# A change to a kernel

A Trainium2 kernel in Tile for eight cores. Each change is traced through the code before it is run; then its result is given, and at the end why.

## The inputs

From the reference program:

~~~python
kernel_name = 'mk_adaln_d1_jaxref_r8_930825'
~~~

The reference program's inputs, by name, type and shape, before any split over the cores:

~~~text
L0_attn_hidden_states: bfloat16 [1, 1024, 512]
L0_attn_wq: bfloat16 [512, 512]
L0_attn_bq: bfloat16 [512]
L0_attn_wk: bfloat16 [512, 512]
L0_attn_bk: bfloat16 [512]
L0_attn_wv: bfloat16 [512, 512]
L0_attn_bv: bfloat16 [512]
L0_attn_wl: bfloat16 [512, 512]
L0_attn_bl: bfloat16 [512]
L0_ffn_gate: bfloat16 [8, 16]
L0_ffn_kernel: bfloat16 [512, 512]
L0_ffn_bias: bfloat16 [512]
L0_ffn_lora_A: bfloat16 [16, 32, 512]
L0_ffn_lora_B: bfloat16 [16, 512, 32]
L0_ffn_lora_A_shared: bfloat16 [32, 512]
L0_ffn_lora_B_shared: bfloat16 [512, 32]
L0_c: bfloat16 [1, 512]
L0_wmod: bfloat16 [512, 3072]
~~~

## The kernel

This version passes the check below.

~~~python
from concourse import bass, mybir, libnrt
from concourse.libnrt import CoreAddress, get_dma_mask_from_physical, logical_to_physical_core_id
BF = mybir.dt.bfloat16
F32 = mybir.dt.float32
ALU = mybir.AluOpType
ACTF = mybir.ActivationFunctionType
AX = mybir.AxisListType
GROUPS = [list(range(8))]
MESH = ("core_a", "core_b", "hbm")
def input_shard_spec():
    return {
        "L0_attn_hidden_states": (None, MESH, None),
        "L0_ffn_gate": (MESH, None),
        "L0_wmod": (None, MESH),
    }
def kernel(tc, ins, outs):
    ins = {k: v[tuple(slice(None) for _ in v.shape)] for k, v in ins.items()}
    with (
        tc.sbuf_pool(name="sb", bufs=1) as sb,
        tc.psum_pool(name="pw", bufs=2) as pw,
        tc.psum_pool(name="pq", bufs=2) as pq,
        tc.psum_pool(name="ps", bufs=2) as ps,
        tc.psum_pool(name="pm", bufs=1) as pm,
        tc.psum_pool(name="pf", bufs=1) as pf,
        tc.manual_schedule(),
    ):
        body(tc, ins, outs[0], sb, pw, pq, ps, pm, pf)
def body(tc, ins, out, sb, pw, pq, ps, pm, pf):
    nc = tc.nc
    V, S, G, PE, SP = nc.vector, nc.scalar, nc.gpsimd, nc.tensor, nc.sync
    tags = {id(pw): "w", id(pq): "q", id(ps): "s", id(pm): "m"}
    qd = [slice(r * 32, (r + 1) * 32) for r in range(4)]
    def t(shape, dt, name):
        return sb.tile(shape, dt, name=name)
    def psum(pool, shape, dt, name):
        return pool.tile(shape, dt, name=name, tag=tags[id(pool)])
    one = nc.const_aps.tensor(1.0, [128, 512], BF)
    S.preload_act_table_set("natural_log_exp_and_others")
    x = t([128, 512], BF, "x")
    c4 = t([128, 4], BF, "c4")
    wm = t([128, 4, 384], BF, "wm")
    w = {n: [t([128, 2, 512], BF, f"w{n}{h}") for h in range(2)] for n in "kqv"}
    kern = t([128, 4, 512], BF, "kern")
    la = t([128, 4, 512], BF, "la")
    lb = t([128, 64, 32], BF, "lb")
    lbs = t([128, 4, 32], BF, "lbs")
    gbc = t([128, 16], BF, "gbc")
    acat = t([64, 512], BF, "acat")
    brow = {n: t([1, 512], BF, "b" + n) for n in "kqvf"}
    def load_w(eng, n, h):
        src = ins["L0_attn_w" + n].rearrange("(c p) i -> p c i", p=128)
        return eng.dma_start(out=w[n][h][:], in_=src[:, 2 * h:2 * h + 2])
    SP.dma_start(out=c4[:], in_=ins["L0_c"][0].rearrange("(p k) -> p k", p=128))
    SP.dma_start(out=wm[:], in_=ins["L0_wmod"].rearrange("(p k) c -> p k c", p=128))
    SP.dma_start(out=x[:], in_=ins["L0_attn_hidden_states"][0])
    load_w(SP, "k", 0)
    load_w(SP, "k", 1)
    load_w(SP, "q", 0)
    wps = pf.tile([128, 256], F32, name="wps")
    def fill(n):
        for _ in range(n):
            PE.matmul(wps[:], one[:, 0:128], one[:, 0:256], start=True, stop=True)
    fill(15)
    ident = t([128, 128], BF, "ident")
    G.memset(ident[:], 0.0)
    G.affine_select(out=ident[:], in_=ident[:], compare_op=ALU.not_equal, fill=1.0, base=0,
                    pattern=[[-1, 128]], channel_multiplier=1)
    qp = t([128, 32, 32], BF, "qp")
    kp = t([128, 32, 32], BF, "kp")
    eps = t([128, 1], F32, "eps")
    nmean = t([128, 1], BF, "nmean")
    V.memset(eps[:], 1e-5)
    V.memset(nmean[:], -1.0 / 512)
    V.memset(kp[:, :, 16:32], 0.0)
    V.memset(qp[:, :, 16:32], 0.0)
    vbd0 = t([128, 2304], BF, "vbd")
    vbd = vbd0[:].rearrange("p (s r t) -> p s r t", s=32, r=4)
    V.memset(vbd0[:].bitcast(F32), 0.0)
    kbd0 = t([128, 4096], BF, "kbd")
    kbd = kbd0[:].rearrange("p (s r t) -> p s r t", s=32, r=4)
    e4 = t([128, 4], F32, "e4")
    s4 = t([128, 4, 2], BF, "s4")
    S.activation(e4[:], c4[:], ACTF.Exp, scale=-1.0)
    S.dma_start(out=brow["k"][:], in_=ins["L0_attn_bk"][None, :])
    S.dma_start(out=gbc[:], in_=ins["L0_ffn_gate"].to_broadcast([128, 16]))
    S.dma_start(out=brow["q"][:], in_=ins["L0_attn_bq"][None, :])
    V.tensor_scalar(e4[:], e4[:], 1.0, None, ALU.add)
    V.reciprocal(e4[:], e4[:])
    V.tensor_tensor(e4[:], e4[:], c4[:], ALU.mult)
    V.tensor_copy(s4[:, :, 0], e4[:])
    V.tensor_tensor(s4[:, :, 1], e4[:], s4[:, :, 0], ALU.subtract)
    mrow_p = [psum(p, [128, 128], F32, "mrow_p") for p in (pm, ps, ps)]
    for k in range(4):
        for c in range(3):
            PE.matmul(mrow_p[c][c * 32:c * 32 + 2], s4[:, k], wm[:, k, c * 128:(c + 1) * 128], start=k == 0, stop=k == 3)
    mrow = t([2, 384], BF, "mrow")
    for c in range(3):
        mrow_i = S.copy(mrow[:, c * 128:(c + 1) * 128], mrow_p[c][c * 32:c * 32 + 2])
    fill(3)
    mall = t([2, 8, 384], BF, "mall")
    i32 = t([128, 32], F32, "i32")
    i8 = t([128, 8], F32, "i8")
    m4 = t([128, 4], F32, "m4")
    m16 = t([128, 16], F32, "m16")
    V.tensor_reduce(i32[:], ident[:].rearrange("p (r q) -> p q r", q=32), AX.X, ALU.add)
    V.tensor_reduce(m4[:], ident[:].rearrange("p (r q) -> p r q", q=32), AX.X, ALU.add)
    V.tensor_reduce(m16[:], ident[:].rearrange("p (n g) -> p n g", g=8), AX.X, ALU.add)
    def stats(src, name):
        st = t([128, 6], F32, "st" + name)
        mv = t([128, 2], F32, "mv" + name)
        rstd = t([128, 1], F32, "rstd" + name)
        V.bn_stats(st[:], src)
        V.bn_aggr(mv[:], st[:])
        S.activation(rstd[:], mv[:, 1:2], ACTF.Ln, bias=eps[:])
        S.activation(rstd[:], rstd[:], ACTF.Exp, scale=-0.5)
        return mv, rstd
    with tc.collective(replica_groups=GROUPS, shared_outs=[mall[:]], sems=1) as cc:
        (rs,) = cc.sems
        inc = cc.remote_dma_broadcast_einops(mall[:], mrow[:], remote_sem=rs, repeat="R p c -> S p R c")
        mv1, rstd1 = stats(x[:], "1")
        cc.wait_inc(rs, inc, acquire=[mall[:]])
    mflat = mall[:].rearrange("p r c -> p (r c)")
    G.memset(kbd0[:].bitcast(F32), 0.0)
    sync = mybir.DependencyInfo(mybir.DependencyClass.Sync, mybir.DependencyReason.DATA)
    dma = load_w(SP, "q", 1)
    tc.add_manual_dep(dma.ins, mrow_i.ins.name, sync, reason="let the exchange go first")
    load_w(SP, "v", 0)
    load_w(SP, "v", 1)
    SP.dma_start(out=brow["v"][:], in_=ins["L0_attn_bv"][None, :])
    SP.dma_start(out=la[:], in_=ins["L0_ffn_lora_A"].rearrange("n r i -> (n r) i").rearrange("(k p) i -> p k i", p=128))
    SP.dma_start(out=kern[:], in_=ins["L0_ffn_kernel"].rearrange("(k p) o -> p k o", p=128))
    SP.dma_start(out=lb[:], in_=ins["L0_ffn_lora_B"].rearrange("n (g o) r -> (n g) o r", g=8))
    pn = t([128, 4], F32, "pn")
    pg = t([128, 1], F32, "pg")
    tmp = t([128, 4, 4], F32, "tmp")
    tmp2 = t([128, 16], F32, "tmp2")
    gsel = t([128, 4, 32], BF, "gsel")
    gsel2 = t([128, 8], BF, "gsel2")
    xh = t([128, 512], BF, "xh")
    V.tensor_reduce(i8[:], ident[:].rearrange("p (n g) -> p g n", g=8), AX.X, ALU.add)
    V.tensor_scalar(xh[:], x[:], mv1[:, 0:1], rstd1[:], ALU.subtract, ALU.mult)
    V.tensor_tensor(tmp[:], gbc[:].rearrange("p (k n) -> p k n", n=4), m4[:].unsqueeze(1).to_broadcast([128, 4, 4]), ALU.mult)
    V.tensor_tensor(tmp2[:], gbc[:], m16[:], ALU.mult)
    V.tensor_reduce(pn[:], tmp[:], AX.X, ALU.add)
    V.tensor_reduce(pg[:], tmp2[:], AX.X, ALU.add)
    for k in range(4):
        G.tensor_scalar(gsel[:, k], i32[:], pn[:, k:k + 1], None, ALU.mult)
    G.tensor_scalar(gsel2[:], i8[:], pg[:], None, ALU.mult)
    wT = {n: t([128, 4, 512], BF, "wT" + n) for n in "kqv"}
    def transpose_w(n, half, copy, kcs=(0, 1, 2, 3)):
        tp = psum(pw, [128, len(kcs), 2, 128], BF, "tp")
        for i, kc in enumerate(kcs):
            for o in range(2):
                PE.transpose(tp[:, i, o], w[n][half][:, o, kc * 128:(kc + 1) * 128], ident[:])
        dst = wT[n][:].rearrange("p k (h f) -> p k h f", h=2)[:, kcs[0]:kcs[-1] + 1, half]
        return copy(dst, tp[:].rearrange("p k o f -> p k (o f)"))
    transpose_w("k", 0, S.copy)
    fill(2)
    transpose_w("k", 1, V.tensor_copy)
    xt_p = [psum(ps, [128, 2, 128], BF, "xt_p") for _ in range(2)]
    for k in range(4):
        PE.transpose(xt_p[k // 2][:, k % 2], xh[:, k * 128:(k + 1) * 128], ident[:])
    cols_p0 = psum(pm, [128, 24], F32, "cols_p")
    cols_p = [cols_p0[:, 0:8], cols_p0[:, 8:24]]
    cols = t([128, 24], F32, "cols")
    def columns(p, js):
        for i, j in enumerate(js):
            for kc in range(4):
                o = j * 512 + kc * 128
                PE.matmul(p[:, i * 4 + kc:i * 4 + kc + 1], mflat[0:2, o:o + 128], one[0:2, 0:1], start=True, stop=True)
    columns(cols_p[0], (0, 1))
    V.tensor_copy(cols[:, 0:4], cols_p[0][:, 0:4])
    V.tensor_scalar(cols[:, 4:8], cols_p[0][:, 4:8], 1.0, None, ALU.add)
    transpose_w("q", 0, S.copy, (0, 1))
    transpose_w("q", 0, V.tensor_copy, (2, 3))
    class Half:
        def __init__(self, n, h):
            self.n, self.cs = n, slice(h * 256, (h + 1) * 256)
            self.p = psum(pq, [128, 256], F32, f"p{n}{h}")
            PE.matmul(self.p[:], one[0:1, 0:128], brow[n][:, self.cs], start=True, stop=False)
        def run(self, lhs, kcs=(0, 2, 1, 3)):
            for kc in kcs:
                PE.matmul(self.p[:], lhs[:, kc], wT[self.n][:, kc, self.cs], start=False, stop=kc == 3)
    kh = [Half("k", h) for h in range(2)]
    hT = t([128, 4, 128], BF, "hT")
    hTp = t([128, 4, 128], BF, "hTp")
    for k in (0, 1):
        V.tensor_scalar(hT[:, k], xt_p[0][:, k], cols[:, 4 + k:5 + k], cols[:, k:k + 1], ALU.mult, ALU.add)
    for k in (2, 3):
        S.activation(hT[:, k], xt_p[1][:, k - 2], ACTF.Identity, scale=cols[:, 4 + k:5 + k], bias=cols[:, k:k + 1])
    for k in (0, 2, 1, 3):
        G.tensor_copy(hTp[:, k].rearrange("p (c a r) -> p c a r", c=4, a=8),
                      hT[:, k].rearrange("p (r a c) -> p c a r", r=4, a=8))
    for r in range(4):
        G.memset(vbd[qd[r], :, r, 16], 1.0)
    G.dma_start(out=acat[32:64, :], in_=ins["L0_ffn_lora_A_shared"])
    G.dma_start(out=lbs[:], in_=ins["L0_ffn_lora_B_shared"].rearrange("(p j) r -> p j r", j=4))
    G.dma_start(out=brow["f"][:], in_=ins["L0_ffn_bias"][None, :])
    columns(cols_p[1], (2, 3, 4, 5))
    def heads(tile, h):
        return tile[:, h * 16:(h + 1) * 16, 0:16]
    def evac_heads(dst, half, h):
        S.copy(heads(dst, h), half.p[:].rearrange("p (h d) -> p h d", d=16))
    def block_transpose(dst, src, h):
        V.transpose(dst[:, :, h * 16:(h + 1) * 16].rearrange("p s h -> p h s"), src[:, h * 16:(h + 1) * 16])
    for h in range(2):
        kh[h].run(hT)
        evac_heads(kp, kh[h], h)
    V.tensor_copy(cols[:, 8:24], cols_p[1])
    graw = cols[:].rearrange("p (j k) -> p j k", k=4)[:, 2:6:3]
    sg = t([128, 2, 4], F32, "sg")
    ag = t([128, 2, 4], F32, "ag")
    gcol = t([128, 8], BF, "gcol")
    colb = t([128, 4], BF, "colb")
    V.tensor_scalar(sg[:], graw, 0.0, 0.5, ALU.is_ge, ALU.subtract)
    V.scalar_tensor_tensor(ag[:], graw, -1.0, graw, ALU.mult, ALU.max)
    V.scalar_tensor_tensor(gcol[:].rearrange("p (j k) -> p j k", k=4), ag[:], 0.25, sg[:], ALU.max, ALU.mult)
    V.tensor_copy(colb[:], cols[:, 12:16])
    V.tensor_scalar(cols[:, 16:20], cols[:, 16:20], 1.0, None, ALU.add)
    kT = t([128, 32, 32], BF, "kT")
    qT = t([128, 32, 32], BF, "qT")
    transpose_w("q", 1, V.tensor_copy, (0, 1))
    transpose_w("q", 1, S.copy, (2, 3))
    block_transpose(kT, kp, 0)
    block_transpose(kT, kp, 1)
    grow_p = psum(pm, [8, 128], BF, "grow_p")
    PE.transpose(grow_p[:], gcol[:], ident[:])
    grow = t([8, 128], BF, "grow")
    S.activation(grow[:], grow_p[:], ACTF.Copy, scale=2.0)
    def gate_rows(j, pool):
        gp = psum(pool, [128, 512], F32, "gp")
        for k in range(4):
            jk = j * 4 + k
            PE.matmul(gp[:, k * 128:(k + 1) * 128], ident[0:8, jk:jk + 1].to_broadcast([8, 128]), grow[:], start=True, stop=True)
        gt = t([128, 512], BF, f"gate{j}")
        S.copy(gt[:], gp[:])
        return gt
    gb = gate_rows(1, pm)
    qh = [Half("q", h) for h in range(2)]
    for h in range(2):
        qh[h].run(hT, (0, 1, 2, 3))
        evac_heads(qp, qh[h], h)
    V.tensor_copy(kbd[qd[0], :, 0, :], kT[qd[0]])
    V.tensor_copy(kbd[qd[1], :, 1, :], kT[qd[1]])
    G.tensor_copy(kbd[qd[3], :, 3, :], kT[qd[3]])
    S.copy(kbd[qd[2], :, 2, :], kT[qd[2]])
    block_transpose(qT, qp, 0)
    block_transpose(qT, qp, 1)
    kg = t([128, 4, 512], BF, "kg")
    for k in range(4):
        G.tensor_tensor(kg[:, k], kern[:, k], gb[:], ALU.mult)
    transpose_w("v", 0, S.copy)
    transpose_w("v", 1, S.copy)
    ga = gate_rows(0, ps)
    a_p = psum(pq, [32, 512], F32, "a_p")
    for k in range(4):
        PE.matmul(a_p[:], gsel[:, k], la[:, k], start=k == 0, stop=k == 3)
    S.copy(acat[0:32, :], a_p[:])
    fill(4)
    scs = []
    for b in range(2):
        sc = psum(ps, [128, 4, 4, 32], F32, "sc")
        for a in range(4):
            for c in range(4):
                s32 = (b * 4 + a) * 4 + c
                PE.matmul(sc[c * 32:(c + 1) * 32, a], qT[:, s32], kbd[:, s32], start=a == 0, stop=False,
                          skip_group_check=True)
        scs.append(sc)
    nms = []
    for b in range(2):
        nm = t([128, 16], BF, f"nm{b}")
        V.tensor_reduce(nm[:], scs[b][:].rearrange("p a r t -> p (a r) t"), AX.X, ALU.max, negate=True)
        nms.append(nm)
    Ps = []
    def softmax_exp(b):
        PE.matmul(scs[b][:].rearrange("p a r t -> p (a r) t"), ident[:], nms[b][:].unsqueeze(2).to_broadcast([128, 16, 32]),
                  start=False, stop=True, skip_group_check=True)
        P = t([128, 16, 32], BF, f"P{b}")
        S.activation(P[:], scs[b][:].rearrange("p a r t -> p (a r) t"), ACTF.Exp, scale=0.25)
        Ps.append(P)
    vs = t([128, 16, 32], BF, "vs")
    vh = [Half("v", h) for h in range(2)]
    vh[0].run(hTp)
    S.copy(vs[:, :, 0:16], vh[0].p[:].rearrange("p (t d) -> p d t", d=16))
    softmax_exp(0)
    vh[1].run(hTp)
    S.copy(vs[:, :, 16:32], vh[1].p[:].rearrange("p (t d) -> p d t", d=16))
    softmax_exp(1)
    bs_p = psum(pm, [32, 4, 128], BF, "bs_p")
    for j in range(4):
        PE.transpose(bs_p[:, j], lbs[:, j], ident[:])
    bcat = t([64, 512], BF, "bcat")
    S.copy(bcat[32:64, :].rearrange("r (p j) -> r j p", j=4), bs_p[:])
    bT_p = psum(pq, [128, 16, 8], F32, "bT_p")
    for g in range(16):
        PE.matmul(bT_p[:, g], lb[:, 4 * g:4 * g + 4], gsel2[:], start=True, stop=True)
    bv = bcat[0:32, :].rearrange("r (og g c) -> r c g og", og=8, c=4)
    for c in range(4):
        S.copy(bv[:, c], bT_p[qd[c]])
    aT_p = psum(pw, [128, 4, 64], BF, "aT_p")
    for k in range(4):
        PE.transpose(aT_p[:, k], acat[:, k * 128:(k + 1) * 128], ident[0:64, 0:64])
    aT = t([128, 4, 64], BF, "aT")
    S.copy(aT[:], aT_p[:])
    bg = t([1, 512], BF, "bg")
    V.tensor_tensor(bg[:], brow["f"][:], gb[0:1, :], ALU.mult)
    z_p = psum(pm, [128, 512], F32, "z_p")
    PE.matmul(z_p[:], one[0:1, 0:128], bg[:], start=True, stop=False)
    for k in range(4):
        PE.matmul(z_p[:], colb[:, k:k + 1].to_broadcast([128, 128]), kg[:, k], start=False, stop=False)
    p_p = psum(pq, [64, 1], F32, "p_p")
    for k in range(4):
        PE.matmul(p_p[:], aT[:, k], colb[:, k:k + 1], start=k == 0, stop=k == 3)
    pv = t([64, 1], BF, "pv")
    S.copy(pv[:], p_p[:])
    vT = t([128, 32, 16], BF, "vT")
    PT = t([128, 32, 32], BF, "PT")
    V.transpose(PT[:, 0:16], Ps[0][:])
    V.transpose(vT[:].rearrange("p s d -> p d s"), vs[:])
    G.tensor_copy(vbd[qd[3], :, 3, 0:16], vT[qd[3]])
    for r in range(3):
        V.tensor_copy(vbd[qd[r], :, r, 0:16], vT[qd[r]])
    V.transpose(PT[:, 16:32], Ps[1][:])
    V.tensor_tensor(bcat[:], bcat[:], gb[0:64, :], ALU.mult)
    gather = [t([128, 7, 256], BF, f"gather{h}") for h in range(2)]
    for h in range(2):
        G.memset(gather[h][:].rearrange("p a b -> p (a b)").bitcast(F32), 0.0)
    w2s = t([128, 4, 512], BF, "w2s")
    w2ps = []
    def merge(k, pool):
        w2p = psum(pool, [128, 512], F32, "w2p")
        PE.matmul(w2p[:], ident[:], kg[:, k], start=True, stop=False)
        PE.matmul(w2p[:], acat[:, k * 128:(k + 1) * 128], bcat[:], start=False, stop=True)
        S.activation(w2s[:, k], w2p[:], ACTF.Copy, scale=cols[:, 16 + k:17 + k])
    cps = []
    for b in range(2):
        cp = psum(pw, [128, 16, 17], F32, "cp")
        for a in range(4):
            for r in range(4):
                i = (b * 4 + a) * 4 + r
                PE.matmul(cp[r * 32:(r + 1) * 32, a * 4:(a + 1) * 4], PT[:, i], vbd[:, i, :, 0:17], start=True, stop=True,
                          skip_group_check=True)
        cps.append(cp)
    PE.matmul(z_p[:], pv[:].to_broadcast([64, 128]), bcat[:], start=False, stop=True)
    for k in range(4):
        merge(k, ps if k < 2 else pq)
    z = t([128, 512], BF, "z")
    S.copy(z[:], z_p[:])
    cx = t([128, 16, 32], BF, "cx")
    for b in range(2):
        ri = t([128, 16], F32, f"ri{b}")
        V.reciprocal(ri[:], cps[b][:, :, 16])
        V.tensor_tensor(cx[:, :, b * 16:(b + 1) * 16].rearrange("p d s -> p s d"), cps[b][:, :, 0:16],
                        ri[:].unsqueeze(2).to_broadcast([128, 16, 16]), ALU.mult)
    cT = t([128, 32, 16], BF, "cT")
    V.transpose(cT[:].rearrange("p h d -> p d h"), cx[:])
    u_p = psum(pm, [1, 512], F32, "u_p")
    for k in range(4):
        PE.matmul(u_p[:], one[:, 0:1], w2s[:, k], start=k == 0, stop=k == 3)
    u = t([1, 512], BF, "u")
    S.copy(u[:], u_p[:])
    cg = t([128, 512], BF, "cg")
    x2 = t([128, 512], BF, "x2")
    V.tensor_tensor(cg[:], cT[:].rearrange("p h d -> p (h d)"), ga[:], ALU.mult)
    V.tensor_tensor(x2[:], cg[:], x[:], ALU.add)
    xt2 = psum(pw, [128, 4, 128], BF, "xt2")
    for k in range(4):
        PE.transpose(xt2[:, k], x2[:, k * 128:(k + 1) * 128], ident[:])
    x2T = t([128, 4, 128], BF, "x2T")
    S.copy(x2T[:], xt2[:])
    mean_p = psum(pw, [1, 128], F32, "mean_p")
    for k in range(4):
        PE.matmul(mean_p[:], nmean[:], x2T[:, k], start=k == 0, stop=k == 3)
    mrow2 = t([1, 128], BF, "mrow2")
    S.copy(mrow2[:], mean_p[:])
    mv2, rstd2 = stats(x2[:], "2")
    x2z = t([128, 512], F32, "x2z")
    V.tensor_tensor(x2z[:], x2[:], z[:], ALU.add)
    mine = [t([128, 256], BF, f"mine{h}") for h in range(2)]
    fps = []
    for h in range(2):
        cs = slice(h * 256, (h + 1) * 256)
        f_p = psum(pq, [128, 256], F32, "f_p")
        for kc in range(4):
            PE.matmul(f_p[:], x2T[:, kc], w2s[:, kc, cs], start=kc == 0, stop=False)
        PE.matmul(f_p[:], mrow2[:], u[:, cs], start=False, stop=True)
        V.scalar_tensor_tensor(mine[h][:], f_p[:], rstd2[:], x2z[:, cs], ALU.mult, ALU.add)
    with tc.collective(replica_groups=GROUPS, shared_outs=[gather[0][:], gather[1][:]], sems=2) as cc:
        rs = cc.sems
        for arm in tc.SwitchCoreId(engines=[mybir.EngineType.Pool], n=128):
            rank = arm.logical % 8
            phys = [logical_to_physical_core_id(arm.logical - rank + r, 0) for r in range(8)]
            masks = [0] + [get_dma_mask_from_physical(phys[r], phys[0]) for r in range(1, 8)]
            if rank == 0:
                cc.wait_entry_barrier(synchronizes=[gather[0][:], gather[1][:]])
                for h in range(2):
                    cc.wait_inc(rs[h], sum(m.bit_count() for m in masks), acquire=[gather[h][:]])
            else:
                peer = CoreAddress.from_physical(phys[0])
                for h in range(2):
                    cc.remote_dma(gather[h][:, rank - 1], mine[h][:], remote_sem=rs[h], pid=peer.pnc,
                                  routing_id=peer.rid, dma_engine_mask=masks[rank])
    dst = out[0, 128:, :].rearrange("(r p) f -> p r f", p=128)
    for h in range(2):
        cs = slice(h * 256, (h + 1) * 256)
        S.dma_start(out=out[0, 0:128, cs], in_=mine[h][:])
        SP.dma_start(out=dst[:, :, cs], in_=gather[h][:])
~~~

## The check

Each version is built for the chip and then run in the instruction-level simulator with its race detector on. The run must end, and the outputs must be finite and agree with the reference within bounds. A version can fail by a data race, a semaphore race, a deadlock, NaN or inf, wrong values, a read of memory that it has not written, or a refusal by the build. The simulator fills memory that was never written with NaN and refuses most reads of bytes that still belong to an earlier tile. Tile gives a tile its slot at its first write; tiles of one tag take their slots in the order in which the code first writes them, while other ready work may be reordered; a deadlock over slots is found when the kernel is built.

## Change 1, to the kernel above

~~~diff
--- before.py
+++ after.py
@@ -1,3 +1,4 @@
+from contextlib import ExitStack
 from concourse import bass, mybir, libnrt
 from concourse.libnrt import CoreAddress, get_dma_mask_from_physical, logical_to_physical_core_id
 BF = mybir.dt.bfloat16
@@ -15,25 +16,19 @@
     }
 def kernel(tc, ins, outs):
     ins = {k: v[tuple(slice(None) for _ in v.shape)] for k, v in ins.items()}
-    with (
-        tc.sbuf_pool(name="sb", bufs=1) as sb,
-        tc.psum_pool(name="pw", bufs=2) as pw,
-        tc.psum_pool(name="pq", bufs=2) as pq,
-        tc.psum_pool(name="ps", bufs=2) as ps,
-        tc.psum_pool(name="pm", bufs=1) as pm,
-        tc.psum_pool(name="pf", bufs=1) as pf,
-        tc.manual_schedule(),
-    ):
-        body(tc, ins, outs[0], sb, pw, pq, ps, pm, pf)
-def body(tc, ins, out, sb, pw, pq, ps, pm, pf):
+    with ExitStack() as stack:
+        sb = stack.enter_context(tc.sbuf_pool(name="sb", bufs=1))
+        banks = {b: stack.enter_context(tc.psum_pool(name="bank" + b, bufs=1)) for b in "ABCDEFGH"}
+        stack.enter_context(tc.manual_schedule())
+        body(tc, ins, outs[0], sb, banks)
+def body(tc, ins, out, sb, banks):
     nc = tc.nc
     V, S, G, PE, SP = nc.vector, nc.scalar, nc.gpsimd, nc.tensor, nc.sync
-    tags = {id(pw): "w", id(pq): "q", id(ps): "s", id(pm): "m"}
     qd = [slice(r * 32, (r + 1) * 32) for r in range(4)]
     def t(shape, dt, name):
         return sb.tile(shape, dt, name=name)
-    def psum(pool, shape, dt, name):
-        return pool.tile(shape, dt, name=name, tag=tags[id(pool)])
+    def psum(bank, shape, dt, name):
+        return banks[bank].tile(shape, dt, name=name, tag=bank)
     one = nc.const_aps.tensor(1.0, [128, 512], BF)
     S.preload_act_table_set("natural_log_exp_and_others")
     x = t([128, 512], BF, "x")
@@ -47,16 +42,19 @@
     gbc = t([128, 16], BF, "gbc")
     acat = t([64, 512], BF, "acat")
     brow = {n: t([1, 512], BF, "b" + n) for n in "kqvf"}
-    def load_w(eng, n, h):
+    def load_w(n, h):
         src = ins["L0_attn_w" + n].rearrange("(c p) i -> p c i", p=128)
-        return eng.dma_start(out=w[n][h][:], in_=src[:, 2 * h:2 * h + 2])
+        return SP.dma_start(out=w[n][h][:], in_=src[:, 2 * h:2 * h + 2])
     SP.dma_start(out=c4[:], in_=ins["L0_c"][0].rearrange("(p k) -> p k", p=128))
     SP.dma_start(out=wm[:], in_=ins["L0_wmod"].rearrange("(p k) c -> p k c", p=128))
+    SP.dma_start(out=gbc[:], in_=ins["L0_ffn_gate"].to_broadcast([128, 16]))
     SP.dma_start(out=x[:], in_=ins["L0_attn_hidden_states"][0])
-    load_w(SP, "k", 0)
-    load_w(SP, "k", 1)
-    load_w(SP, "q", 0)
-    wps = pf.tile([128, 256], F32, name="wps")
+    load_w("k", 0)
+    load_w("k", 1)
+    load_w("q", 0)
+    SP.dma_start(out=brow["k"][:], in_=ins["L0_attn_bk"][None, :])
+    SP.dma_start(out=brow["q"][:], in_=ins["L0_attn_bq"][None, :])
+    wps = psum("F", [128, 256], F32, "wps")
     def fill(n):
         for _ in range(n):
             PE.matmul(wps[:], one[:, 0:128], one[:, 0:256], start=True, stop=True)
@@ -69,43 +67,42 @@
     kp = t([128, 32, 32], BF, "kp")
     eps = t([128, 1], F32, "eps")
     nmean = t([128, 1], BF, "nmean")
+    s4 = t([128, 4, 32], BF, "s4")
+    i32 = t([128, 32], F32, "i32")
+    i8 = t([128, 8], F32, "i8")
+    m4 = t([128, 4], F32, "m4")
+    m16 = t([128, 16], F32, "m16")
+    vbd0 = t([128, 2304], BF, "vbd")
+    vbd = vbd0[:].rearrange("p (s r t) -> p s r t", s=32, r=4)
+    kbd0 = t([128, 4096], BF, "kbd")
+    kbd = kbd0[:].rearrange("p (s r t) -> p s r t", s=32, r=4)
     V.memset(eps[:], 1e-5)
     V.memset(nmean[:], -1.0 / 512)
+    V.memset(s4[:], 0.0)
     V.memset(kp[:, :, 16:32], 0.0)
+    V.tensor_reduce(i32[:], ident[:].rearrange("p (r q) -> p q r", q=32), AX.X, ALU.add)
+    V.tensor_reduce(m4[:], ident[:].rearrange("p (r q) -> p r q", q=32), AX.X, ALU.add)
+    V.tensor_reduce(m16[:], ident[:].rearrange("p (n g) -> p n g", g=8), AX.X, ALU.add)
+    V.tensor_reduce(i8[:], ident[:].rearrange("p (n g) -> p g n", g=8), AX.X, ALU.add)
     V.memset(qp[:, :, 16:32], 0.0)
-    vbd0 = t([128, 2304], BF, "vbd")
-    vbd = vbd0[:].rearrange("p (s r t) -> p s r t", s=32, r=4)
-    V.memset(vbd0[:].bitcast(F32), 0.0)
-    kbd0 = t([128, 4096], BF, "kbd")
-    kbd = kbd0[:].rearrange("p (s r t) -> p s r t", s=32, r=4)
+    G.memset(vbd0[:].bitcast(F32), 0.0)
     e4 = t([128, 4], F32, "e4")
-    s4 = t([128, 4, 2], BF, "s4")
     S.activation(e4[:], c4[:], ACTF.Exp, scale=-1.0)
-    S.dma_start(out=brow["k"][:], in_=ins["L0_attn_bk"][None, :])
-    S.dma_start(out=gbc[:], in_=ins["L0_ffn_gate"].to_broadcast([128, 16]))
-    S.dma_start(out=brow["q"][:], in_=ins["L0_attn_bq"][None, :])
     V.tensor_scalar(e4[:], e4[:], 1.0, None, ALU.add)
     V.reciprocal(e4[:], e4[:])
     V.tensor_tensor(e4[:], e4[:], c4[:], ALU.mult)
     V.tensor_copy(s4[:, :, 0], e4[:])
     V.tensor_tensor(s4[:, :, 1], e4[:], s4[:, :, 0], ALU.subtract)
-    mrow_p = [psum(p, [128, 128], F32, "mrow_p") for p in (pm, ps, ps)]
+    mrow_p = psum("A", [96, 128], F32, "mrow_p")
     for k in range(4):
         for c in range(3):
-            PE.matmul(mrow_p[c][c * 32:c * 32 + 2], s4[:, k], wm[:, k, c * 128:(c + 1) * 128], start=k == 0, stop=k == 3)
-    mrow = t([2, 384], BF, "mrow")
-    for c in range(3):
-        mrow_i = S.copy(mrow[:, c * 128:(c + 1) * 128], mrow_p[c][c * 32:c * 32 + 2])
+            PE.matmul(mrow_p[c * 32:(c + 1) * 32], s4[:, k], wm[:, k, c * 128:(c + 1) * 128], start=k == 0, stop=k == 3,
+                      skip_group_check=True)
+    mrow = t([96, 128], BF, "mrow")
+    mrow_i = S.activation(mrow[:], mrow_p[:], ACTF.Identity, bias=i32[0:96, 2:3])
     fill(3)
-    mall = t([2, 8, 384], BF, "mall")
-    i32 = t([128, 32], F32, "i32")
-    i8 = t([128, 8], F32, "i8")
-    m4 = t([128, 4], F32, "m4")
-    m16 = t([128, 16], F32, "m16")
-    V.tensor_reduce(i32[:], ident[:].rearrange("p (r q) -> p q r", q=32), AX.X, ALU.add)
-    V.tensor_reduce(m4[:], ident[:].rearrange("p (r q) -> p r q", q=32), AX.X, ALU.add)
-    V.tensor_reduce(m16[:], ident[:].rearrange("p (n g) -> p n g", g=8), AX.X, ALU.add)
-    def stats(src, name):
+    mall = t([96, 8, 128], BF, "mall")
+    def stats(src, name, mid=None):
         st = t([128, 6], F32, "st" + name)
         mv = t([128, 2], F32, "mv" + name)
         rstd = t([128, 1], F32, "rstd" + name)
@@ -119,16 +116,18 @@
         inc = cc.remote_dma_broadcast_einops(mall[:], mrow[:], remote_sem=rs, repeat="R p c -> S p R c")
         mv1, rstd1 = stats(x[:], "1")
         cc.wait_inc(rs, inc, acquire=[mall[:]])
-    mflat = mall[:].rearrange("p r c -> p (r c)")
     G.memset(kbd0[:].bitcast(F32), 0.0)
     sync = mybir.DependencyInfo(mybir.DependencyClass.Sync, mybir.DependencyReason.DATA)
-    dma = load_w(SP, "q", 1)
+    dma = load_w("q", 1)
     tc.add_manual_dep(dma.ins, mrow_i.ins.name, sync, reason="let the exchange go first")
-    load_w(SP, "v", 0)
-    load_w(SP, "v", 1)
+    load_w("v", 0)
+    load_w("v", 1)
     SP.dma_start(out=brow["v"][:], in_=ins["L0_attn_bv"][None, :])
     SP.dma_start(out=la[:], in_=ins["L0_ffn_lora_A"].rearrange("n r i -> (n r) i").rearrange("(k p) i -> p k i", p=128))
+    SP.dma_start(out=acat[32:64, :], in_=ins["L0_ffn_lora_A_shared"])
     SP.dma_start(out=kern[:], in_=ins["L0_ffn_kernel"].rearrange("(k p) o -> p k o", p=128))
+    SP.dma_start(out=lbs[:], in_=ins["L0_ffn_lora_B_shared"].rearrange("(p j) r -> p j r", j=4))
+    SP.dma_start(out=brow["f"][:], in_=ins["L0_ffn_bias"][None, :])
     SP.dma_start(out=lb[:], in_=ins["L0_ffn_lora_B"].rearrange("n (g o) r -> (n g) o r", g=8))
     pn = t([128, 4], F32, "pn")
     pg = t([128, 1], F32, "pg")
@@ -137,51 +136,47 @@
     gsel = t([128, 4, 32], BF, "gsel")
     gsel2 = t([128, 8], BF, "gsel2")
     xh = t([128, 512], BF, "xh")
-    V.tensor_reduce(i8[:], ident[:].rearrange("p (n g) -> p g n", g=8), AX.X, ALU.add)
-    V.tensor_scalar(xh[:], x[:], mv1[:, 0:1], rstd1[:], ALU.subtract, ALU.mult)
     V.tensor_tensor(tmp[:], gbc[:].rearrange("p (k n) -> p k n", n=4), m4[:].unsqueeze(1).to_broadcast([128, 4, 4]), ALU.mult)
     V.tensor_tensor(tmp2[:], gbc[:], m16[:], ALU.mult)
     V.tensor_reduce(pn[:], tmp[:], AX.X, ALU.add)
     V.tensor_reduce(pg[:], tmp2[:], AX.X, ALU.add)
+    V.tensor_scalar(xh[:], x[:], mv1[:, 0:1], rstd1[:], ALU.subtract, ALU.mult)
     for k in range(4):
         G.tensor_scalar(gsel[:, k], i32[:], pn[:, k:k + 1], None, ALU.mult)
     G.tensor_scalar(gsel2[:], i8[:], pg[:], None, ALU.mult)
     wT = {n: t([128, 4, 512], BF, "wT" + n) for n in "kqv"}
-    def transpose_w(n, half, copy, kcs=(0, 1, 2, 3)):
-        tp = psum(pw, [128, len(kcs), 2, 128], BF, "tp")
+    def transpose_w(n, half, bank, kcs=(0, 1, 2, 3)):
+        tp = psum(bank, [128, len(kcs), 2, 128], BF, "tp")
         for i, kc in enumerate(kcs):
             for o in range(2):
                 PE.transpose(tp[:, i, o], w[n][half][:, o, kc * 128:(kc + 1) * 128], ident[:])
         dst = wT[n][:].rearrange("p k (h f) -> p k h f", h=2)[:, kcs[0]:kcs[-1] + 1, half]
-        return copy(dst, tp[:].rearrange("p k o f -> p k (o f)"))
-    transpose_w("k", 0, S.copy)
+        return lambda copy: copy(dst, tp[:].rearrange("p k o f -> p k (o f)"))
+    transpose_w("k", 0, "B")(S.copy)
     fill(2)
-    transpose_w("k", 1, V.tensor_copy)
-    xt_p = [psum(ps, [128, 2, 128], BF, "xt_p") for _ in range(2)]
+    transpose_w("k", 1, "C", (0, 1))(V.tensor_copy)
+    transpose_w("k", 1, "D", (2, 3))(S.copy)
+    xt_p = [psum(b, [128, 2, 128], BF, "xt_p") for b in "EG"]
     for k in range(4):
         PE.transpose(xt_p[k // 2][:, k % 2], xh[:, k * 128:(k + 1) * 128], ident[:])
-    cols_p0 = psum(pm, [128, 24], F32, "cols_p")
-    cols_p = [cols_p0[:, 0:8], cols_p0[:, 8:24]]
+    cols_p = psum("A", [128, 24], F32, "cols_p")
     cols = t([128, 24], F32, "cols")
-    def columns(p, js):
-        for i, j in enumerate(js):
+    def columns(js):
+        for j in js:
             for kc in range(4):
-                o = j * 512 + kc * 128
-                PE.matmul(p[:, i * 4 + kc:i * 4 + kc + 1], mflat[0:2, o:o + 128], one[0:2, 0:1], start=True, stop=True)
-    columns(cols_p[0], (0, 1))
-    V.tensor_copy(cols[:, 0:4], cols_p[0][:, 0:4])
-    V.tensor_scalar(cols[:, 4:8], cols_p[0][:, 4:8], 1.0, None, ALU.add)
-    transpose_w("q", 0, S.copy, (0, 1))
-    transpose_w("q", 0, V.tensor_copy, (2, 3))
+                r, c = divmod(j * 4 + kc, 3)
+                rows = slice(c * 32, c * 32 + (3 if j in (1, 4) else 2))
+                PE.matmul(cols_p[:, j * 4 + kc:j * 4 + kc + 1], mall[rows, r], one[rows, 0:1], start=True, stop=True)
+    columns((0, 1))
+    V.tensor_copy(cols[:, 0:8], cols_p[:, 0:8])
     class Half:
-        def __init__(self, n, h):
+        def __init__(self, n, h, bank):
             self.n, self.cs = n, slice(h * 256, (h + 1) * 256)
-            self.p = psum(pq, [128, 256], F32, f"p{n}{h}")
+            self.p = psum(bank, [128, 256], F32, f"p{n}{h}")
             PE.matmul(self.p[:], one[0:1, 0:128], brow[n][:, self.cs], start=True, stop=False)
         def run(self, lhs, kcs=(0, 2, 1, 3)):
             for kc in kcs:
                 PE.matmul(self.p[:], lhs[:, kc], wT[self.n][:, kc, self.cs], start=False, stop=kc == 3)
-    kh = [Half("k", h) for h in range(2)]
     hT = t([128, 4, 128], BF, "hT")
     hTp = t([128, 4, 128], BF, "hTp")
     for k in (0, 1):
@@ -191,75 +186,72 @@
     for k in (0, 2, 1, 3):
         G.tensor_copy(hTp[:, k].rearrange("p (c a r) -> p c a r", c=4, a=8),
                       hT[:, k].rearrange("p (r a c) -> p c a r", r=4, a=8))
-    for r in range(4):
-        G.memset(vbd[qd[r], :, r, 16], 1.0)
-    G.dma_start(out=acat[32:64, :], in_=ins["L0_ffn_lora_A_shared"])
-    G.dma_start(out=lbs[:], in_=ins["L0_ffn_lora_B_shared"].rearrange("(p j) r -> p j r", j=4))
-    G.dma_start(out=brow["f"][:], in_=ins["L0_ffn_bias"][None, :])
-    columns(cols_p[1], (2, 3, 4, 5))
+    evq0 = transpose_w("q", 0, "B")
+    kh = [Half("k", 0, "C"), Half("k", 1, "D")]
+    columns((2, 3, 4, 5))
+    evq0(V.tensor_copy)
+    sg = t([128, 2, 4], F32, "sg")
+    ag = t([128, 2, 4], F32, "ag")
+    gcol = t([128, 8], BF, "gcol")
+    colb = t([128, 4], BF, "colb")
+    graw = cols[:].rearrange("p (j k) -> p j k", k=4)[:, 2:6:3]
+    V.tensor_copy(cols[:, 8:24], cols_p[:, 8:24])
+    V.tensor_scalar(sg[:], graw, 0.0, 0.5, ALU.is_ge, ALU.subtract)
+    V.scalar_tensor_tensor(ag[:], graw, -1.0, graw, ALU.mult, ALU.max)
+    V.tensor_copy(colb[:], cols[:, 12:16])
+    V.scalar_tensor_tensor(gcol[:].rearrange("p (j k) -> p j k", k=4), ag[:], 0.25, sg[:], ALU.max, ALU.mult)
     def heads(tile, h):
         return tile[:, h * 16:(h + 1) * 16, 0:16]
     def evac_heads(dst, half, h):
         S.copy(heads(dst, h), half.p[:].rearrange("p (h d) -> p h d", d=16))
     def block_transpose(dst, src, h):
         V.transpose(dst[:, :, h * 16:(h + 1) * 16].rearrange("p s h -> p h s"), src[:, h * 16:(h + 1) * 16])
+    kT = t([128, 32, 32], BF, "kT")
+    qT = t([128, 32, 32], BF, "qT")
+    grow = t([8, 128], BF, "grow")
+    qh = [None, None]
     for h in range(2):
         kh[h].run(hT)
         evac_heads(kp, kh[h], h)
-    V.tensor_copy(cols[:, 8:24], cols_p[1])
-    graw = cols[:].rearrange("p (j k) -> p j k", k=4)[:, 2:6:3]
-    sg = t([128, 2, 4], F32, "sg")
-    ag = t([128, 2, 4], F32, "ag")
-    gcol = t([128, 8], BF, "gcol")
-    colb = t([128, 4], BF, "colb")
-    V.tensor_scalar(sg[:], graw, 0.0, 0.5, ALU.is_ge, ALU.subtract)
-    V.scalar_tensor_tensor(ag[:], graw, -1.0, graw, ALU.mult, ALU.max)
-    V.scalar_tensor_tensor(gcol[:].rearrange("p (j k) -> p j k", k=4), ag[:], 0.25, sg[:], ALU.max, ALU.mult)
-    V.tensor_copy(colb[:], cols[:, 12:16])
-    V.tensor_scalar(cols[:, 16:20], cols[:, 16:20], 1.0, None, ALU.add)
-    kT = t([128, 32, 32], BF, "kT")
-    qT = t([128, 32, 32], BF, "qT")
-    transpose_w("q", 1, V.tensor_copy, (0, 1))
-    transpose_w("q", 1, S.copy, (2, 3))
-    block_transpose(kT, kp, 0)
-    block_transpose(kT, kp, 1)
-    grow_p = psum(pm, [8, 128], BF, "grow_p")
+        block_transpose(kT, kp, h)
+    V.tensor_copy(kbd[qd[0], :, 0, :], kT[qd[0]])
+    V.tensor_copy(kbd[qd[1], :, 1, :], kT[qd[1]])
+    G.tensor_copy(kbd[qd[2], :, 2, :], kT[qd[2]])
+    G.tensor_copy(kbd[qd[3], :, 3, :], kT[qd[3]])
+    for r in range(4):
+        G.memset(vbd[qd[r], :, r, 16], 1.0)
+    evq1 = transpose_w("q", 1, "E")
+    grow_p = psum("A", [8, 128], BF, "grow_p")
     PE.transpose(grow_p[:], gcol[:], ident[:])
-    grow = t([8, 128], BF, "grow")
+    evq1(S.copy)
+    qh[0] = Half("q", 0, "G")
+    qh[0].run(hT, (0, 1, 2, 3))
+    evac_heads(qp, qh[0], 0)
     S.activation(grow[:], grow_p[:], ACTF.Copy, scale=2.0)
-    def gate_rows(j, pool):
-        gp = psum(pool, [128, 512], F32, "gp")
+    block_transpose(qT, qp, 0)
+    evv0 = transpose_w("v", 0, "C")
+    qh[1] = Half("q", 1, "B")
+    qh[1].run(hT, (0, 1, 2, 3))
+    evac_heads(qp, qh[1], 1)
+    block_transpose(qT, qp, 1)
+    def gate_rows(j, bank):
+        gp = psum(bank, [128, 512], F32, "gp")
         for k in range(4):
             jk = j * 4 + k
             PE.matmul(gp[:, k * 128:(k + 1) * 128], ident[0:8, jk:jk + 1].to_broadcast([8, 128]), grow[:], start=True, stop=True)
         gt = t([128, 512], BF, f"gate{j}")
-        S.copy(gt[:], gp[:])
-        return gt
-    gb = gate_rows(1, pm)
-    qh = [Half("q", h) for h in range(2)]
-    for h in range(2):
-        qh[h].run(hT, (0, 1, 2, 3))
-        evac_heads(qp, qh[h], h)
-    V.tensor_copy(kbd[qd[0], :, 0, :], kT[qd[0]])
-    V.tensor_copy(kbd[qd[1], :, 1, :], kT[qd[1]])
-    G.tensor_copy(kbd[qd[3], :, 3, :], kT[qd[3]])
-    S.copy(kbd[qd[2], :, 2, :], kT[qd[2]])
-    block_transpose(qT, qp, 0)
-    block_transpose(qT, qp, 1)
+        return gt, lambda: S.copy(gt[:], gp[:])
+    gb, evgb = gate_rows(1, "A")
+    evv1 = transpose_w("v", 1, "D")
+    evgb()
+    evv0(S.copy)
+    evv1(V.tensor_copy)
     kg = t([128, 4, 512], BF, "kg")
     for k in range(4):
         G.tensor_tensor(kg[:, k], kern[:, k], gb[:], ALU.mult)
-    transpose_w("v", 0, S.copy)
-    transpose_w("v", 1, S.copy)
-    ga = gate_rows(0, ps)
-    a_p = psum(pq, [32, 512], F32, "a_p")
-    for k in range(4):
-        PE.matmul(a_p[:], gsel[:, k], la[:, k], start=k == 0, stop=k == 3)
-    S.copy(acat[0:32, :], a_p[:])
-    fill(4)
     scs = []
     for b in range(2):
-        sc = psum(ps, [128, 4, 4, 32], F32, "sc")
+        sc = psum("EB"[b], [128, 4, 4, 32], F32, "sc")
         for a in range(4):
             for c in range(4):
                 s32 = (b * 4 + a) * 4 + c
@@ -279,73 +271,52 @@
         S.activation(P[:], scs[b][:].rearrange("p a r t -> p (a r) t"), ACTF.Exp, scale=0.25)
         Ps.append(P)
     vs = t([128, 16, 32], BF, "vs")
-    vh = [Half("v", h) for h in range(2)]
+    vh = [Half("v", 0, "G"), Half("v", 1, "A")]
     vh[0].run(hTp)
     S.copy(vs[:, :, 0:16], vh[0].p[:].rearrange("p (t d) -> p d t", d=16))
-    softmax_exp(0)
     vh[1].run(hTp)
     S.copy(vs[:, :, 16:32], vh[1].p[:].rearrange("p (t d) -> p d t", d=16))
+    softmax_exp(0)
     softmax_exp(1)
-    bs_p = psum(pm, [32, 4, 128], BF, "bs_p")
+    vT = t([128, 32, 16], BF, "vT")
+    PT = t([128, 32, 32], BF, "PT")
+    V.transpose(vT[:].rearrange("p s d -> p d s"), vs[:])
+    V.transpose(PT[:, 0:16], Ps[0][:])
+    for r in range(4):
+        V.tensor_copy(vbd[qd[r], :, r, 0:16], vT[qd[r]])
+    V.transpose(PT[:, 16:32], Ps[1][:])
+    a_p = psum("C", [32, 512], F32, "a_p")
+    for k in range(4):
+        PE.matmul(a_p[:], gsel[:, k], la[:, k], start=k == 0, stop=k == 3)
+    S.copy(acat[0:32, :], a_p[:])
+    bs_p = psum("D", [32, 4, 128], BF, "bs_p")
     for j in range(4):
         PE.transpose(bs_p[:, j], lbs[:, j], ident[:])
     bcat = t([64, 512], BF, "bcat")
     S.copy(bcat[32:64, :].rearrange("r (p j) -> r j p", j=4), bs_p[:])
-    bT_p = psum(pq, [128, 16, 8], F32, "bT_p")
+    bT_p = psum("G", [128, 16, 8], F32, "bT_p")
     for g in range(16):
         PE.matmul(bT_p[:, g], lb[:, 4 * g:4 * g + 4], gsel2[:], start=True, stop=True)
     bv = bcat[0:32, :].rearrange("r (og g c) -> r c g og", og=8, c=4)
     for c in range(4):
         S.copy(bv[:, c], bT_p[qd[c]])
-    aT_p = psum(pw, [128, 4, 64], BF, "aT_p")
+    V.tensor_tensor(bcat[:], bcat[:], gb[0:64, :], ALU.mult)
+    bg = t([1, 512], BF, "bg")
+    G.tensor_tensor(bg[:], brow["f"][:], gb[0:1, :], ALU.mult)
+    aT_p = psum("C", [128, 4, 64], BF, "aT_p")
     for k in range(4):
         PE.transpose(aT_p[:, k], acat[:, k * 128:(k + 1) * 128], ident[0:64, 0:64])
     aT = t([128, 4, 64], BF, "aT")
     S.copy(aT[:], aT_p[:])
-    bg = t([1, 512], BF, "bg")
-    V.tensor_tensor(bg[:], brow["f"][:], gb[0:1, :], ALU.mult)
-    z_p = psum(pm, [128, 512], F32, "z_p")
-    PE.matmul(z_p[:], one[0:1, 0:128], bg[:], start=True, stop=False)
-    for k in range(4):
-        PE.matmul(z_p[:], colb[:, k:k + 1].to_broadcast([128, 128]), kg[:, k], start=False, stop=False)
-    p_p = psum(pq, [64, 1], F32, "p_p")
-    for k in range(4):
-        PE.matmul(p_p[:], aT[:, k], colb[:, k:k + 1], start=k == 0, stop=k == 3)
-    pv = t([64, 1], BF, "pv")
-    S.copy(pv[:], p_p[:])
-    vT = t([128, 32, 16], BF, "vT")
-    PT = t([128, 32, 32], BF, "PT")
-    V.transpose(PT[:, 0:16], Ps[0][:])
-    V.transpose(vT[:].rearrange("p s d -> p d s"), vs[:])
-    G.tensor_copy(vbd[qd[3], :, 3, 0:16], vT[qd[3]])
-    for r in range(3):
-        V.tensor_copy(vbd[qd[r], :, r, 0:16], vT[qd[r]])
-    V.transpose(PT[:, 16:32], Ps[1][:])
-    V.tensor_tensor(bcat[:], bcat[:], gb[0:64, :], ALU.mult)
-    gather = [t([128, 7, 256], BF, f"gather{h}") for h in range(2)]
-    for h in range(2):
-        G.memset(gather[h][:].rearrange("p a b -> p (a b)").bitcast(F32), 0.0)
-    w2s = t([128, 4, 512], BF, "w2s")
-    w2ps = []
-    def merge(k, pool):
-        w2p = psum(pool, [128, 512], F32, "w2p")
-        PE.matmul(w2p[:], ident[:], kg[:, k], start=True, stop=False)
-        PE.matmul(w2p[:], acat[:, k * 128:(k + 1) * 128], bcat[:], start=False, stop=True)
-        S.activation(w2s[:, k], w2p[:], ACTF.Copy, scale=cols[:, 16 + k:17 + k])
     cps = []
     for b in range(2):
-        cp = psum(pw, [128, 16, 17], F32, "cp")
+        cp = psum("EB"[b], [128, 16, 17], F32, "cp")
         for a in range(4):
             for r in range(4):
                 i = (b * 4 + a) * 4 + r
                 PE.matmul(cp[r * 32:(r + 1) * 32, a * 4:(a + 1) * 4], PT[:, i], vbd[:, i, :, 0:17], start=True, stop=True,
                           skip_group_check=True)
         cps.append(cp)
-    PE.matmul(z_p[:], pv[:].to_broadcast([64, 128]), bcat[:], start=False, stop=True)
-    for k in range(4):
-        merge(k, ps if k < 2 else pq)
-    z = t([128, 512], BF, "z")
-    S.copy(z[:], z_p[:])
     cx = t([128, 16, 32], BF, "cx")
     for b in range(2):
         ri = t([128, 16], F32, f"ri{b}")
@@ -354,33 +325,57 @@
                         ri[:].unsqueeze(2).to_broadcast([128, 16, 16]), ALU.mult)
     cT = t([128, 32, 16], BF, "cT")
     V.transpose(cT[:].rearrange("p h d -> p d h"), cx[:])
-    u_p = psum(pm, [1, 512], F32, "u_p")
-    for k in range(4):
-        PE.matmul(u_p[:], one[:, 0:1], w2s[:, k], start=k == 0, stop=k == 3)
-    u = t([1, 512], BF, "u")
-    S.copy(u[:], u_p[:])
+    p_p = psum("D", [64, 1], F32, "p_p")
+    for k in range(4):
+        PE.matmul(p_p[:], aT[:, k], colb[:, k:k + 1], start=k == 0, stop=k == 3)
+    pv = t([64, 1], BF, "pv")
+    S.copy(pv[:], p_p[:])
+    ga, evga = gate_rows(0, "C")
+    evga()
+    w2s = t([128, 4, 512], BF, "w2s")
+    def merge(k, bank):
+        w2p = psum(bank, [128, 512], F32, "w2p")
+        PE.matmul(w2p[:], ident[:], kg[:, k], start=True, stop=False)
+        PE.matmul(w2p[:], acat[:, k * 128:(k + 1) * 128], bcat[:], start=False, stop=True)
+        S.activation(w2s[:, k], w2p[:], ACTF.Copy, scale=cols[:, 16 + k:17 + k])
+    for k in range(4):
+        merge(k, "GDCG"[k])
+    z_p = psum("A", [128, 512], F32, "z_p")
+    PE.matmul(z_p[:], one[0:1, 0:128], bg[:], start=True, stop=False)
+    for k in range(4):
+        PE.matmul(z_p[:], colb[:, k:k + 1].to_broadcast([128, 128]), kg[:, k], start=False, stop=False)
+    PE.matmul(z_p[:], pv[:].to_broadcast([64, 128]), bcat[:], start=False, stop=True)
+    z = t([128, 512], BF, "z")
+    S.copy(z[:], z_p[:])
+    gather = [t([128, 7, 256], BF, f"gather{h}") for h in range(2)]
+    for h in range(2):
+        G.memset(gather[h][:].rearrange("p a b -> p (a b)").bitcast(F32), 0.0)
     cg = t([128, 512], BF, "cg")
     x2 = t([128, 512], BF, "x2")
     V.tensor_tensor(cg[:], cT[:].rearrange("p h d -> p (h d)"), ga[:], ALU.mult)
     V.tensor_tensor(x2[:], cg[:], x[:], ALU.add)
-    xt2 = psum(pw, [128, 4, 128], BF, "xt2")
+    xt2 = psum("E", [128, 4, 128], BF, "xt2")
     for k in range(4):
         PE.transpose(xt2[:, k], x2[:, k * 128:(k + 1) * 128], ident[:])
     x2T = t([128, 4, 128], BF, "x2T")
     S.copy(x2T[:], xt2[:])
-    mean_p = psum(pw, [1, 128], F32, "mean_p")
+    u_p = psum("A", [1, 512], F32, "u_p")
+    for k in range(4):
+        PE.matmul(u_p[:], one[:, 0:1], w2s[:, k], start=k == 0, stop=k == 3)
+    u = t([1, 512], BF, "u")
+    mv2, rstd2 = stats(x2[:], "2")
+    S.copy(u[:], u_p[:])
+    mean_p = psum("B", [1, 128], F32, "mean_p")
     for k in range(4):
         PE.matmul(mean_p[:], nmean[:], x2T[:, k], start=k == 0, stop=k == 3)
     mrow2 = t([1, 128], BF, "mrow2")
     S.copy(mrow2[:], mean_p[:])
-    mv2, rstd2 = stats(x2[:], "2")
     x2z = t([128, 512], F32, "x2z")
     V.tensor_tensor(x2z[:], x2[:], z[:], ALU.add)
     mine = [t([128, 256], BF, f"mine{h}") for h in range(2)]
-    fps = []
     for h in range(2):
         cs = slice(h * 256, (h + 1) * 256)
-        f_p = psum(pq, [128, 256], F32, "f_p")
+        f_p = psum("CD"[h], [128, 256], F32, "f_p")
         for kc in range(4):
             PE.matmul(f_p[:], x2T[:, kc], w2s[:, kc, cs], start=kc == 0, stop=False)
         PE.matmul(f_p[:], mrow2[:], u[:, cs], start=False, stop=True)
~~~

### Trace

1. Hunks in order.
 - Pools: the PSUM pools become eight one-slot pools, tags "A" to "H"; `load_w` loses its engine argument.
 - DMAs: `gbc`, `brow`, `acat[32:64]` and `lbs` loads move to SP.
 - Setup: `s4` grows to [128,4,32] and is zeroed; the `i32`, `i8`, `m4` and `m16` reductions move earlier; `vbd0` is zeroed on G.
 - Modulation: three `mrow_p` tiles become one [96,128] tile in A; `mrow` becomes [96,128] and `mall` [96,8,128], with a bias column `i32[0:96,2:3]`.
 - `columns` reads rows at partition 0, 32 or 64 and writes one tile in A.
 - Middle: `transpose_w` and `gate_rows` return deferred copies; attention, merge and final stages move and get bank letters.

2. Can a bank wait on itself? Walk each tag in code order.
 - A: `mrow_p`, `cols_p`, `grow_p`, `gp`, `vh[1]`, `z_p`, `u_p`. `cols_p` is last read by `V.tensor_copy(cols[:, 8:24], cols_p[:, 8:24])`, before `grow_p`. `grow_p` is read by the `grow` activation before `gate_rows(1, "A")`, and `evgb()` precedes `Half("v", 1, "A")`.
 - B: tp k0, tp q0, `qh[1]`, `sc[1]`, `cp[1]`, `mean_p`. `evq0(V.tensor_copy)` precedes `Half("q", 1, "B")`, and `softmax_exp(1)` precedes `cp[1]`.
 - C: tp, `kh[0]`, tp v0, `a_p`, `aT_p`, `gp`, merge 2, `f_p`. `evv0(S.copy)` precedes `a_p`.
 - D: tp, `kh[1]`, tp v1, `bs_p`, `p_p`, merge 1, `f_p`. `evv1(V.tensor_copy)` precedes `bs_p`.
 - E: `xt_p[0]`, tp q1, `sc[0]`, `cp[0]`, `xt2`. G: `xt_p[1]`, `qh[0]`, `vh[0]`, `bT_p`, merge 0, merge 3.
 Every tile's last reader stands ahead of its successor's first write, so all slot waits point backwards in the code. No cycle is visible. The largest tp is 4*2*128*2 = 2048 bytes, one bank; seven used tags fit eight banks.

3. Are the new rows written before they are broadcast? `V.memset(s4[:], 0.0)` covers all 32 columns, then columns 0 and 1 get the high and low parts. Each matmul to `mrow_p[c * 32:(c + 1) * 32]` thus writes 32 rows, and c = 0, 1, 2 fill 96. All of `mrow` and then `mall` holds finite data.

4. Three groups are open at once in bank A during the k loop. Does the start of c = 1 clear the bits of c = 0? The Trainium skill's PSUM page gives a zero region of bank times written quadrants; each c owns one quadrant (0-31, 32-63, 64-95). The partial sums survive. These are column tiles with K=128, which may share a bank on disjoint partitions.

5. The +1 terms. `i32[p,q]` is 1 where p mod 32 = q, so bias column 2 is 1 on partitions 2, 34 and 66. Row c*32+2 of `mrow` becomes 1.0 and rows 0 and 1 are unchanged. `columns` takes three rows for j in (1, 4), else two: that adds 1 to cols 4:8 and 16:20, exactly the two removed `tensor_scalar` additions. Values agree.

6. Index mapping. Formerly the offset was (j*4+kc)*128 in rows of 384. Now `divmod(j * 4 + kc, 3)`: index 0 gives r=0, c=0; index 11 gives r=3, c=2; index 23 gives r=7, c=2. All lie inside [96,8,128]. `one[rows, 0:1]` shares the same start partition, and 0, 32, 64 are legal starts.

7. What do those starts mean for the array? For j=0, kc=0..3 the operands are rows 0:2, 32:34, 64:66, 0:2, with K=2; j=1 gives K=3. The row tile follows the operands' start partition, so successive matmuls run in row groups 0, 32, 64, 0 of the same tiling mode. All write `cols_p[:, j * 4 + kc:j * 4 + kc + 1]`: 128 partitions, one column each, in the single bank A. In the old text every one read `mflat[0:2, ...]`, always row group 0.

8. Does anything order two such writes? Question: is the PE queue enough? The Trainium skill's TensorE page says that matmuls in different row groups run concurrently, starting about 4 ns apart. Its PSUM page says that different row tiles may not access one bank at the same time, that software must synchronise them, and that colliding ones raise `PSUM_COLLISION`, or give silently wrong sums at 1-2 columns. These matmuls write one column each, in all four quadrants. Disjoint columns do not help, since the hazard is per bank and quadrant.

9. Could Tile supply a wait? Two TensorE instructions on one tile get only queue order, which excludes precisely the row-tile case. `cols_p` is one tile, so no bank separation arises. In `columns((0, 1))` there are eight matmuls in a row with no other PE instruction between them; `columns((2, 3, 4, 5))` repeats it sixteen times. The suspicion stands: unordered writes to one bank.

10. Do other matmuls share this pattern? `Half` mixes K=1 at row 0 with K=128; `gate_rows` uses `ident[0:8]`; merge uses K=128 and 64 from row 0. None start at 32 or 64, so the conflict is confined to `columns`.

11. Remaining places. `G.memset(vbd[qd[r], :, r, 16], 1.0)` follows the G zeroing and writes SBUF. `G.tensor_copy` of `kbd` quadrant 2 and the G product `bg` have SBUF operands only, legal for that engine. `bcat` is multiplied by `gb` after all four `bv` copies and before merge. `gather` is zeroed before the collective and its entry barrier. The argument `mid=None` is never read. `f_p` in C and D follows the merge activations.

12. Weighing: slots, values and initialisation close. The one open fault is step 8: consecutive row tiles 0, 32 and 64 write bank A with nothing between them, on every schedule. Whether the race detector models row-tile overlap is not shown, which leaves room for a pass. The forecast is a PSUM bank conflict reported in `columns((0, 1))`.

Verdict before the run: it fails with a data race (chance of passing: 40 in 100).

### Result

The version failed with a data race.

~~~text
concourse.bass_interp.WorkerRaceCondition: Worker process crashed during simulation: 1 (exit code 1), 2 (exit code 1), 3 (exit code 1), 4 (exit code 1), 5 (exit code 1), 6 (exit code 1), 7 (exit code 1), 8 (exit code 1)
Worker 1 raised bass_rust.PsumBankConflict: PSUM bank conflict (core 0): PE WRITE(cols_p_293) and the earlier PE WRITE(cols_p_293) both use PSUM bank 0, partitions 0-31, and nothing orders them: the earlier instruction is PE instruction #106 and engine PE is only synchronized with PE instructions through #54. PSUM collision: two Tensor Engine matmuls from different row tiles (stationary operands at SBUF partitions 0 and 32, tiling mode 32x128) write the same PSUM bank quadrant (partitions 0-127 and 0-127) without ordering. The PE array runs different row tiles of one tiling mode concurrently;  [cut]
Prior Instruction I-295 :  PE Matmult out=[dt.float32@cols_p_293_set:[[24, 128], [1, 1]]] in=[dt.bfloat16@const-bfloat16-1.0_set:[[1, 2], [0, 1]], dt.bfloat16@mall_219_set:[[1024, 2], [1, 128]]] start_tensor_calc=True stop_tensor_calc=True tile_size=(32, 128) tile_position=(0, 0) ldweights=False  layer=timed_kernel
Current Instruction I-296 :  PE Matmult out=[dt.float32@cols_p_293_set+1:[[24, 128], [1, 1]]] in=[dt.bfloat16@const-bfloat16-1.0_set+32:[[1, 2], [0, 1]], dt.bfloat16@mall_219_set+32768:[[1024, 2], [1, 128]]] start_tensor_calc=True stop_tensor_calc=True tile_size=(32, 128) tile_position=(32, 0) ldweights=False  layer=timed_kernel
Prior Instruction Traceback:
File "kernel.py", line 23, in kernel
body(tc, ins, outs[0], sb, banks)
File "kernel.py", line 170, in body
columns((0, 1))
File "kernel.py", line 169, in columns
PE.matmul(cols_p[:, j * 4 + kc:j * 4 + kc + 1], mall[rows, r], one[rows, 0:1], start=True, stop=True)
E
~~~

## Trying a fix

Steps 7 to 9 found this fault. The message's I-295 and I-296 are the kc=0 and kc=1 matmuls of `columns((0, 1))`: tile positions (0, 0) and (32, 0), mode 32x128, both into `cols_p_293` in PSUM bank 0, with PE instruction #106 unordered. One row tile for every column cures it.

~~~diff
--- before.py
+++ after.py
@@ -85,4 +85,8 @@
     V.tensor_reduce(m16[:], ident[:].rearrange("p (n g) -> p n g", g=8), AX.X, ALU.add)
     V.tensor_reduce(i8[:], ident[:].rearrange("p (n g) -> p g n", g=8), AX.X, ALU.add)
+    sel = t([128, 2, 3], BF, "sel")
+    idq = ident[:].rearrange("p (r q) -> p r q", q=32)
+    V.tensor_tensor(sel[:, 0], idq[:, 0:3, 0], idq[:, 0:3, 1], ALU.add)
+    V.tensor_copy(sel[:, 1], m4[:, 0:3])
     V.memset(qp[:, :, 16:32], 0.0)
     G.memset(vbd0[:].bitcast(F32), 0.0)
@@ -166,6 +170,6 @@
             for kc in range(4):
                 r, c = divmod(j * 4 + kc, 3)
-                rows = slice(c * 32, c * 32 + (3 if j in (1, 4) else 2))
-                PE.matmul(cols_p[:, j * 4 + kc:j * 4 + kc + 1], mall[rows, r], one[rows, 0:1], start=True, stop=True)
+                plus = 1 if j in (1, 4) else 0
+                PE.matmul(cols_p[:, j * 4 + kc:j * 4 + kc + 1], mall[:, r], sel[0:96, plus, c:c + 1], start=True, stop=True)
     columns((0, 1))
     V.tensor_copy(cols[:, 0:8], cols_p[:, 0:8])
~~~

Every column matmul now contracts all 96 rows from partition 0, so no second row tile exists. `sel[:, 0]` picks rows 32c and 32c+1; `sel[:, 1]` takes the whole quadrant, whose row 2 is 1 and rows 3 to 31 are zero. Values stay the same, and `sel` holds twelve bytes per partition. The K=96 tile size and the code after `columns`, which the first run never reached, are the remaining risks; both look sound. Chance of passing: 84 in 100.

The patched version passed the check.

The run confirms that the 24 column matmuls, all starting at partition 0, no longer conflict in bank A, that K=96 is accepted, and that `sel` keeps the values and the folded +1; the patched version was not run on a chip. The patch cures the fault and adds no wait between the column matmuls. It gives up the short K=2 and K=3 operands and any overlap of their row tiles, and adds `sel` with two Vector instructions. The printed code shows no second place to mend.

## Why change 1 failed

The deciding rule is on the Trainium skill's PSUM page: different row tiles of one tiling mode may not write one bank × quadrant at once, and software must order them. Queue order is not enough.

In the kernel before change 1, every such matmul read `mflat[0:2, ...]`, so all shared row tile 0.

The hazard is real on a chip: for such writes the same page reports, as measured, error 1004 at four or more columns per matmul and silently wrong sums at 1-2 columns. These write one column each, so wrong values without an error are the case to expect.

The trace in hindsight. Steps 7 to 9 decided it, and they hold: the row groups, the missing order and the single tile.

Recounted: eight matmuls in the first call and sixteen in the second, 24 in all, at starts 0, 32, 64 in turn. Index 11 gives r=3, c=2 and 23 gives r=7, c=2.

The first result settles step 12's doubt whether the detector models row tiles; it does. The patched version keeps the bank order of step 2, the one-bank layout of `mrow_p` of step 4 and the bias column of step 5, and its pass supports all three.

To carry over. When a change puts small-K matmul operands at different start partitions (0, 32, 64 or 96), list the row tile of each matmul and the bank and quadrants it writes; different row tiles of one tiling mode that write one bank × quadrant need separate banks or quadrants, a real wait or an explicit drain between them, or, as here, one common row tile.
